# A change to a kernel

A Trainium2 kernel in raw Bass. Each change is traced through the code before it is run; then its result is given, and at the end why.

## The inputs

From the reference program:

~~~python
kernel_name = 'mk_macaron_d1_jaxref_r8_15e8fd'
_drawn_inputs = setup_inputs
def setup_inputs(seed: int=0):
    np.random.seed(seed)
    _w = jnp.asarray
    def _L0_attn_setup():
        import jax, jax.numpy as jnp
        import numpy as np
        D_MODEL = 128
        N_HEADS = 16
        WINDOW = 32
        SEQ = 512
        BATCH = 1
        NEG_INF = -1e+30
        key = jax.random.key(seed)
        ks = jax.random.split(key, 5)
        scale = 0.02
        inp = {'x': jax.random.normal(ks[0], (BATCH, SEQ, D_MODEL), jnp.float32)}
        for i, name in enumerate(['Wq', 'Wk', 'Wv', 'Wo']):
            inp[name] = jax.random.normal(ks[1 + i], (D_MODEL, D_MODEL), jnp.float32) * scale
        for name in ['bq', 'bk', 'bv', 'bo']:
            inp[name] = jnp.zeros((D_MODEL,), jnp.float32)
        return inp
    _L0_attn_in = _L0_attn_setup()
    def _L0_ffn_setup():
        import jax, jax.numpy as jnp
        import numpy as np
        D_MODEL = 128
        D_FF = 512
        NUM_EXPERTS = 8
        key = jax.random.key(seed)
        ks = jax.random.split(key, 8)
        scale_in = 1.0 / np.sqrt(D_MODEL)
        scale_ff = 1.0 / np.sqrt(D_FF)
        x = jax.random.normal(ks[0], (4, 256, D_MODEL), dtype=jnp.float32)
        gate_w = jax.random.uniform(ks[1], (NUM_EXPERTS, D_MODEL), jnp.float32, -scale_in, scale_in)
        gate_b = jax.random.uniform(ks[2], (NUM_EXPERTS,), jnp.float32, -scale_in, scale_in)
        expert_bias = jnp.zeros((NUM_EXPERTS,), dtype=jnp.float32)
        w1 = jax.random.uniform(ks[3], (NUM_EXPERTS, D_MODEL, D_FF), jnp.float32, -scale_in, scale_in)
        b1 = jax.random.uniform(ks[4], (NUM_EXPERTS, D_FF), jnp.float32, -scale_in, scale_in)
        w2 = jax.random.uniform(ks[5], (NUM_EXPERTS, D_FF, D_MODEL), jnp.float32, -scale_ff, scale_ff)
        b2 = jax.random.uniform(ks[6], (NUM_EXPERTS, D_MODEL), jnp.float32, -scale_ff, scale_ff)
        return {'x': x, 'gate_w': gate_w, 'gate_b': gate_b, 'expert_bias': expert_bias, 'w1': w1, 'b1': b1, 'w2': w2, 'b2': b2}
    _L0_ffn_in = _L0_ffn_setup()
    _d = {'L0_attn_x': _L0_attn_in['x'], 'L0_attn_Wq': _L0_attn_in['Wq'], 'L0_attn_bq': _L0_attn_in['bq'], 'L0_attn_Wk': _L0_attn_in['Wk'], 'L0_attn_bk': _L0_attn_in['bk'], 'L0_attn_Wv': _L0_attn_in['Wv'], 'L0_attn_bv': _L0_attn_in['bv'], 'L0_attn_Wo': _L0_attn_in['Wo'], 'L0_attn_bo': _L0_attn_in['bo'], 'L0_ffn_gate_w': _L0_ffn_in['gate_w'], 'L0_ffn_gate_b': _L0_ffn_in['gate_b'], 'L0_ffn_expert_bias': _L0_ffn_in['expert_bias'], 'L0_ffn_w1': _L0_ffn_in['w1'], 'L0_ffn_b1': _L0_ffn_in['b1'], 'L0_ffn_w2': _L0_ffn_in['w2'], 'L0_ffn_b2': _L0_ffn_in['b2']}
    _x0 = _d['L0_attn_x']
    _d['L0_attn_x'] = jax.random.normal(jax.random.fold_in(jax.random.key(seed), 1), (16, 256, 128), dtype=_x0.dtype)
    del _x0
    return _d
def setup_inputs(seed=0):
    import zlib
    import numpy as np
    out = dict(_drawn_inputs(seed))
    spreads = {'L0_attn_bq': (0.0, 0.8),
     'L0_attn_bk': (0.0, 0.8),
     'L0_attn_bv': (0.0, 0.301),
     'L0_attn_bo': (0.0, 0.1),
     'L0_ffn_expert_bias': (0.0, 0.1)}
    factors = {'L0_attn_Wq': 8.0, 'L0_attn_Wk': 8.0, 'L0_attn_Wv': 3.79}
    for name, (base, spread) in spreads.items():
        noise = np.random.default_rng([zlib.crc32(name.encode()), seed]).standard_normal(out[name].shape)
        drawn = base * np.exp(spread * noise) if base else spread * noise
        out[name] = jnp.asarray(drawn.astype(out[name].dtype))
    for name, factor in factors.items():
        out[name] = (out[name] * factor).astype(out[name].dtype)
    return out
~~~

## The kernel

This version passes the check below. Parts that the changes do not touch are left out, as marked.

~~~python
from contextlib import ExitStack
import numpy as np
import concourse.bass as bass
from concourse import mybir
F32 = mybir.dt.float32
BF16 = mybir.dt.bfloat16
I32 = mybir.dt.int32
ALU = mybir.AluOpType
ACT = mybir.ActivationFunctionType
AX = mybir.AxisListType
P = 128
BATCH, SEQ, D = 16, 256, 128
HEADS, HD, WINDOW = 16, 8, 32
EXPERTS, DFF = 8, 512
EPS = 1e-5
NEG = -1e30
TOKENS = BATCH * SEQ
TILES = TOKENS // P
HALF_TILES = TILES // 2
HALF_TOKENS = TOKENS // 2
GROUP = 4
GATES0 = TILES // GROUP
def gates(L, g):
    return g + 1 if L == 0 else GATES0 + 2 * g + 2
GROUPS = TILES // GROUP
FTILES = TILES + EXPERTS - 1
FIRST_TILES = -(-(HALF_TOKENS - EXPERTS * (P - 1)) // P)
FIRST_HALF = HALF_TILES + EXPERTS - 1
TABLE_TILE = 5
EBITS = 3
EDIGITS = 24 // EBITS
EWORDS = -(-FTILES // EDIGITS)
FC = DFF // P
QB = 32
NQB = SEQ // QB
G4 = HEADS // 4
KPAD = QB + SEQ
VW = QB + 4
SCALE = float(HD) ** -0.5
AHEAD = 4
REGION = TOKENS // P + 1
SPARE = EXPERTS * REGION
BLOCKS = SPARE + FTILES - TILES
SEGMENTS = 3 * EXPERTS
RING = 12
EBITS = 3
EDIGITS = 24 // EBITS
EWORDS = -(-FTILES // EDIGITS)
FC = DFF // P
QB = 32
NQB = SEQ // QB
G4 = HEADS // 4
KPAD = QB + SEQ
VW = QB + 4
SCALE = float(HD) ** -0.5
AHEAD = 4
CONSTS = {}
_at = 0
for _name, _n in (("ident", P), ("mask", 2 * QB), ("mask_first", 2 * QB), ("head_col", 4),
                  ("before", P), ("rank_down", EXPERTS), ("tile_steps", TILES), ("tile_ends", HALF_TILES),
# ... lines 61 to 66 left out
N_CONSTS = _at
def constants():
    c = np.zeros((P, N_CONSTS), np.float32)
    def put(name, a):
        at, n = CONSTS[name]
        c[:, at:at + n] = np.broadcast_to(a, (P, n))
# ... lines 73 to 94 left out
    put("segment_expert", np.tile(e, 3)[None, :])
    put("digit", np.tile(float(EXPERTS) ** np.arange(EDIGITS), EWORDS)[None, :])
    return c
ROW = D + 4
NO_TOKEN = TOKENS
def numbers():
    return (P * np.arange(TILES)[None, :] + np.arange(P)[:, None]).astype(np.int32)
def wait(eng, sem, value):
    if isinstance(value, int) and value <= 0:
        return
    eng.wait_ge(sem, value)
class Experts:
    def __init__(self, eng, name):
        self.eng = eng
        self.words = [eng.alloc_register(f"{name}_experts{w}") for w in range(EWORDS)]
    def load(self, table, w):
        self.eng.reg_load(self.words[w], table[0:1, w:w + 1])
    def of(self, J):
        j = J % FTILES
        e = (self.eng.snap(self.words[j // EDIGITS]) // EXPERTS ** (j % EDIGITS)) % EXPERTS
        return self.eng.snap(e, min_val=0, max_val=EXPERTS - 1)
class Chain:
    def __init__(self, eng, sem):
        self.eng, self.sem, self.k = eng, sem, 0
    def mark(self, ins):
        self.k += 1
        return ins.then_inc(self.sem, 1)
    def wait(self):
        self.eng.wait_ge(self.sem, self.k)
    def then(self, ins):
        self.mark(ins)
        self.wait()
def macaron(nc, x, Wq, bq, Wk, bk, Wv, bv, Wo, bo, gate_w, gate_b, expert_bias, w1, b1, w2, b2, consts, ids, out):
    with ExitStack() as ctx:
        def sb(name, shape, dt=F32):
            return ctx.enter_context(nc.sbuf_tensor(name, shape, dt))
        def sem(name):
            return ctx.enter_context(nc.semaphore(name))
        X = sb("X", [P, TILES, D])
        XN = sb("XN", [P, TILES, ROW])
        YG = sb("YG", [P, HALF_TILES, D])
# ... lines 136 to 139 left out
        WQ, WK, WV, WO = (sb(n, [P, D]) for n in ("WQ", "WK", "WV", "WO"))
        BQKV = sb("BQKV", [P, 3])
        BO = sb("BO", [P, D])
        GW = sb("GW", [P, EXPERTS])
        GB = sb("GB", [P, 2, EXPERTS])
        GBS = sb("GBS", [P, EXPERTS])
        C = sb("C", [P, N_CONSTS])
        def const(name):
            at, n = CONSTS[name]
            return C[:, at:at + n]
# ... lines 150 to 155 left out
        BQM = sb("BQM", [P, 4])
        GT = sb("GT", [P, 2, GROUP * D])
        L = sb("L", [P, TILES, EXPERTS])
# ... lines 159 to 202 left out
        IDS = sb("IDS", [P, TILES], I32)
        pads = sb("pads", [P, ROW])
        AN = sb("AN", [P, 2, 2, D])
        AT = sb("AT", [P, 2, SEQ])
        QH = sb("QH", [P, 2, NQB, 4 * QB])
        KS = sb("KS", [P, 2, KPAD])
        WVX = sb("WVX", [P, 4, 3, QB])
        VB = sb("VB", [P, 2, NQB * 2 * G4, VW])
        top = sb("top", [P, G4 * NQB])
        E = sb("E", [P, 2, G4 * NQB, QB])
        PT = sb("PT", [P, 2, G4 * NQB, QB])
        PU = sb("PU", [P, 2, G4 * NQB, QB])
        rden = sb("rden", [P, 2 * G4, 4])
        ON = sb("ON", [P, 2, D])
        OT = sb("OT", [P, SEQ])
        PS = ctx.enter_context(nc.psum_tensor("PS", [P, 8, 512], F32))
        BANK_ACT, BANK_DVE = 6, 7
        GATE_X_B, GATE_L_B = (BANK_ACT, 0), (BANK_DVE, 1)
        TURN_B, QK_B, V_B, O_B = 4, 5, 6, 7
        LOGITS_AT = 2 * G4 * VW
        RANK_AT, COUNT_AT = LOGITS_AT + 2 * EXPERTS, LOGITS_AT + 6 * EXPERTS
        RANK_B, COUNT_B = (2, 3), (5, 4)
        TABLE_AT = 2 * P
        TABLE_IN_O = COUNT_AT + EXPERTS
        XT_B, HA_B, HB_B, Y_B = (0, 1), (2, 3), (4, 5), (6, 7)
        xs_d = [nc.dram_tensor(f"sorted_x{L}", [BLOCKS * P, ROW], F32, kind="Internal").ap() for L in range(2)]
        y_d = nc.dram_tensor("y_by_token", [TOKENS, D], F32, kind="Internal").ap()
        x_d = x.rearrange("b s d -> (b s) d")
        out_d = out.rearrange("b s d -> (b s) d")
        x_loaded = [sem(f"x_loaded{g}") for g in range(GATES0)]
        w_gate = sem("w_gate_loaded")
        w_attention = sem("w_attention_loaded")
# ... lines 235 to 239 left out
        ids_loaded = sem("ids_loaded")
        y_back = [sem(f"y_back{q}") for q in range(GATES0)]
        x_mid = sem("x_after_ffn")
        out_stored = [sem(f"out_stored{h}") for h in range(2)]
        const_ready = sem("const_ready")
        const_half = sem("minus_half_ready")
        bufs_zeroed = sem("bufs_zeroed")
# ... lines 247 to 259 left out
        gl_full = sem("gl_full")
        gl_done = sem("gl_done")
# ... lines 262 to 304 left out
        N_GATE, N_ATTENTION = 5, 7
        block = ctx.enter_context(nc.Block())
        def done(J):
            return AHEAD + J + 1
        def slot_free(J):
            return AHEAD + J - 1
        def lap(J):
            return J // RING * 16
        def y_landed(eng, end):
            for s in range(RING):
                eng.wait_ge(y_scattered[s], 16 * len(range(s, end, RING)))
        @block.sync
        def _(sp):
            x_t = x_d.rearrange("(t p) d -> p t d", p=P)
            y_t = y_d.rearrange("(t p) d -> p t d", p=P)
            out_t = out_d.rearrange("(t p) d -> p t d", p=P)
            for G in range(GATES0):
                tiles = slice(G * GROUP, (G + 1) * GROUP)
                sp.dma_start(X[:, tiles, :], x_t[:, tiles, :]).then_inc(x_loaded[G], 16)
# ... lines 324 to 332 left out
            def store_pads(L):
                sp.wait_ge(pads_known, L + 1)
                for e in range(EXPERTS):
                    row = sp.value_load(pad_row[L][0:1, e:e + 1], min_val=0, max_val=(SPARE - 1) * P)
                    sp.dma_start(xs_d[L][bass.ds(row, P), :], pads[:]).then_inc(pads_stored[L], 16)
# ... lines 338 to 362 left out
            def store_x(b):
                sp.wait_ge(o_read, b + 1)
                sp.dma_start(out_t[:, 2 * b:2 * b + 2, :], X[:, 2 * b:2 * b + 2, :]
                             ).then_inc(out_stored[b * 2 // HALF_TILES], 16)
# ... lines 367 to 391 left out
        def _(pool):
# ... lines 393 to 397 left out
            pool.memset(eps[:], EPS)
            chain.then(pool.memset(minus_half[:], -0.5))
            pool.sem_inc(const_half, 1)
            pool.memset(VB[:], 0.0)
            pool.memset(KS[:], 0.0).then_inc(bufs_zeroed, 1)
            def scatter(L, tiles):
                pool.wait_ge(slots_ready, GROUPS * L + tiles[-1] // GROUP + 1)
                for t in tiles:
                    pool.indirect_dma_start(
                        out=xs_d[L], out_offset=bass.IndirectOffsetOnAxis(ap=slot[L][:, t:t + 1], axis=0),
                        in_=XN[:, t, :], in_offset=None).then_inc(scattered[L][t // HALF_TILES], 16)
            def add_y(J):
                L, j = divmod(J, FTILES)
                if L == 1 and j in (0, FIRST_TILES):
                    pool.wait_ge(out_stored[0 if j == 0 else 1], 16 * BATCH // 2)
                pool.wait_ge(y_ready, done(J))
                pool.indirect_dma_start(
                    out=out_d if L else y_d,
                    out_offset=bass.IndirectOffsetOnAxis(ap=xs[:, J % RING, D:D + 1].bitcast(I32), axis=0),
                    in_=ys[:, J % RING, :], in_offset=None, bounds_check=TOKENS - 1, oob_is_err=False,
                    compute_op=ALU.add if L else ALU.bypass).then_inc(y_scattered[J % RING], 16)
            def rsqrt(first, n):
                tiles = slice(first, first + n)
                chain.then(pool.tensor_tensor(var_eps[:, tiles], mv[:, tiles, 1], eps[:, tiles], ALU.add))
                return pool.tensor_tensor(rstd[:, tiles], var_eps[:, tiles], minus_half[:, tiles], ALU.pow)
            def gate_rsqrt(G, n):
                pool.wait_ge(gate_mv_ready, G + n)
                rsqrt(G * GROUP, n * GROUP).then_inc(gate_rstd_ready, n)
            def normalised(dst, b, k):
                pool.sem_inc(pool_waits, 1)
                chain.then(pool.tensor_tensor(dst, x_of(b), mv[:, k:k + 2, 0:1].broadcast_to([P, 2, D]), ALU.subtract))
                return pool.tensor_tensor(dst, dst, rstd[:, k:k + 2].unsqueeze(2).broadcast_to([P, 2, D]), ALU.mult)
            def x_of(b):
                return X[:, b * 2:b * 2 + 2, :]
            def mask_previous(b, s):
                pool.wait_ge(pt_ready, b + 1)
                wait(pool, pv_full, b - 1)
                pool.tensor_tensor(PU[:, s], PT[:, s], const("previous").unsqueeze(1).broadcast_to([P, G4 * NQB, QB]),
                                   ALU.mult).then_inc(pu_ready, 1)
            def step(b, s, have):
                p = (b - 7) // 2
                if 0 <= p < BATCH // 2:
                    first = p * GROUP + (b + 1) % 2 * 2
                    pool.wait_ge(gn_ready, GATES0 + 2 * p + 2)
                    scatter(1, range(first, first + 2))
                if have(-1):
                    mask_previous(b - 1, 1 - s)
                if have(3) or have(-3):
                    o = 1 - s
                    pool.wait_ge(mv_ready, b - FIRST_STEP)
                    chain.then(rsqrt(4 * o, 4))
                    if have(-3):
                        normalised(XN[:, 2 * b - 6:2 * b - 4, 0:D], b - 3, 4 * o + 2).then_inc(gn_ready, 1)
                    if have(3):
                        wait(pool, at_full, b + 2)
                        normalised(AN[:, o], b + 3, 4 * o).then_inc(an_ready, 1)
            for G in range(4):
                gate_rsqrt(G, 1)
            scatter(0, range(0, 4))
            gate_rsqrt(4, 4)
            for g in range(1, GROUPS):
                scatter(0, range(g * GROUP, (g + 1) * GROUP))
            pool.wait_ge(w_attention, 16 * N_ATTENTION)
            pool.wait_ge(const_ready, 1)
            wv = WV[:].rearrange("p (g r j) -> p r g j", r=4, j=HD)
            for t, sign in enumerate((-1.0, 1.0, 1.0)):
                for r in range(4):
                    pool.tensor_scalar(WVX[:, r, t, :].rearrange("p (g j) -> p g j", j=HD), wv[:, r], sign, None, ALU.mult)
            chain.then(pool.tensor_copy(VB[:, :, :, QB:VW].rearrange("p s m h -> p (s m) h"),
                                        const("quarter_col").unsqueeze(1).broadcast_to([P, 2 * NQB * 2 * G4, 4])))
            pool.sem_inc(weights_turned, 1)
            for h in range(2):
                pool.wait_ge(scattered[0][h], 16 * HALF_TILES)
            for j in range(FTILES):
                for b, at in AHEAD_STEPS:
                    if j == at + 1:
                        straight_step(step, b)
                add_y(j)
            attention_schedule(step, AHEAD_STEPS[-1][0] + 1)
            for b in range(3):
                straight_step(step, LAST_STEP + b)
            for J in range(FTILES, 2 * FTILES):
                add_y(J)
        @block.scalar
        def _(act):
            def setup(*loads):
                for dst, src in loads:
                    act.dma_start(dst, src).then_inc(w_gate, 16)
            setup((C[:], consts), (GW[:], gate_w))
            act.wait_ge(const_half, 1)
            nc.scalar.activation(warm[:], minus_half[:, 0:1], ACT.Identity)
            setup((GB[:, 0, :], gate_b.partition_broadcast(P)), (GB[:, 1, :], expert_bias.partition_broadcast(P)),
                  (BQKV[:, 0:1], bq.rearrange("(p o) -> p o", o=1)))
            act.dma_start(IDS[:], ids).then_inc(ids_loaded, 16)
            e = Experts(act, "act")
            for c in (xt_ready, w2_ready, ha_ready, gt_ready):
                act.sem_inc(c, AHEAD)
            def gate_norm(G):
                act.wait_ge(gate_scale_ready, G + 1)
                for tile in range(G * GROUP, (G + 1) * GROUP):
                    last = nc.scalar.activation(XN[:, tile, 0:D], X[:, tile, :], ACT.Identity,
                                                bias=minus_mean_rstd[:, tile:tile + 1], scale=rstd[:, tile:tile + 1])
                last.then_inc(gn_ready, 1)
            def gate_turned(G, s, n, bank):
                act.wait_ge(gx_full, G + 1)
                act.wait_ge(gl_full, AHEAD + G - 1)
                nc.scalar.copy(GT[:, s, 0:n * D], PS[:, bank, 0:n * D]).then_inc(gt_ready, 1)
            def ffn(L):
                first, end = L * FTILES, (L + 1) * FTILES
                def xte(J):
                    act.wait_ge(xt_full, done(J))
                    act.wait_ge(hb_full, slot_free(J))
                    nc.scalar.copy(xT[:, J % 2, :], PS[:, XT_B[J % 2], 0:P]).then_inc(xt_ready, 1)
                def relu(J):
                    s, expert = J % 2, e.of(J)
                    act.wait_ge(ha_full, done(J))
                    for c in range(FC // 2):
                        last = nc.scalar.activation(hT[:, s, c, :], PS[:, HA_B[s], c * P:(c + 1) * P], ACT.Relu,
                                                    bias=B1[:, bass.ds(expert, 1), c])
                    last.then_inc(ha_ready, 1)
# ... lines 518 to 529 left out
                relu(first)
                for J in range(first, end):
                    j = J + 1 - first
                    if j == FIRST_TILES:
                        act.wait_ge(route_ready, 2 * L + 2)
                    if j == FIRST_TILES or j % EDIGITS == 0 and FIRST_TILES < j < FTILES:
                        e.load(experts_of[2 * L + 1], j // EDIGITS)
                    if J + 2 < end:
                        xte(J + 2)
                    if J + 1 < end:
                        relu(J + 1)
                        place_w2(J + 1)
                act.sem_inc(act_phase, 1)
            def at_copy(b, s):
                act.wait_ge(at_full, b + 1)
                wait(act, v_full, b - 1)
                nc.scalar.copy(AT[:, s, :], PS[:, TURN_B, 0:SEQ]).then_inc(at_ready, 1)
            def qk_copy(b, s):
                act.wait_ge(qk_full, b + 1)
                wait(act, s_full, b - 1)
                for h in range(4):
                    nc.scalar.activation(QH[:, s, :, h * QB:(h + 1) * QB],
                                         PS[:, QK_B, 0:SEQ].rearrange("p (k q) -> p k q", q=QB), ACT.Identity,
                                         bias=BQM[:, h:h + 1], scale=const("head_col")[:, h:h + 1])
                nc.scalar.activation(KS[:, s, QB:KPAD], PS[:, QK_B, SEQ:2 * SEQ], ACT.Identity,
                                     bias=BQKV[:, 1:2]).then_inc(qk_ready, 1)
            def copy_previous(b, s):
                act.wait_ge(s_full, b + 1)
                wait(act, pt_ready, b - 1)
                nc.scalar.copy(E[:, s], PS[:, 0:G4, :].rearrange("p g (m w k) -> p (g m) w k", w=2, k=QB)[:, :, 0, :]
                               ).then_inc(s_half, 1)
            def exp(b, s):
                act.wait_ge(s_ready, b + 1)
                e2 = E[:, s].rearrange("p m k -> p (m k)")
                nc.scalar.activation(e2, e2, ACT.Exp, scale=SCALE).then_inc(e_ready, 1)
            def gate_copy(b, s, beside):
                act.wait_ge(gx_full, GATES0 + b + 1)
                if beside:
                    act.wait_ge(ot_full, b + 3)
                act.wait_ge(gl_full, AHEAD + GATES0 + b - 1)
                nc.scalar.copy(GT[:, s, 0:2 * D], PS[:, TURN_B, SEQ:2 * SEQ]).then_inc(gt_ready, 1)
            def ot_bias(b):
                act.wait_ge(ot_full, b + 1)
                wait(act, o_full, b)
                nc.scalar.activation(OT[:], PS[:, TURN_B, 0:SEQ], ACT.Identity, bias=BQKV[:, 2:3]).then_inc(ot_ready, 1)
            def values(b, s):
                act.wait_ge(v_full, b + 1)
                wait(act, pv_full, b - 1)
                for r in range(4):
                    rows = slice(32 * r, 32 * r + 32)
                    last = nc.scalar.copy(VB[rows, s, :, r * HD:(r + 1) * HD],
                                          PS[rows, V_B, :].rearrange("p (m j) -> p m j", j=HD))
                last.then_inc(v_ready, 1)
            def step(b, s, have):
                if have(2):
                    at_copy(b + 2, s)
                if have(0):
                    values(b, s)
                if have(1):
                    copy_previous(b + 1, 1 - s)
                if have(0):
                    exp(b, s)
                if have(2):
                    qk_copy(b + 2, s)
                if have(-3):
                    gate_copy(b - 3, 1 - s, have(-1))
                if have(-1):
                    ot_bias(b - 1)
            for h in range(2):
                first, end = 4 * h, 4 * h + 4
                gate_norm(first)
                gate_norm(first + 1)
                for G in range(first, end):
                    gate_turned(G, G % 2, GROUP, GATE_X_B[G % 2])
                    if G + 2 < end:
                        gate_norm(G + 2)
            act.wait_ge(w_ffn, 64)
            nc.scalar.mul(B2[:], B2[:], 0.5).then_inc(b2_halved, 1)
            act.sem_inc(act_phase, 1)
            ffn(0)
            act.wait_ge(w_attention, 16 * N_ATTENTION)
            act.wait_ge(weights_turned, 1)
            act.wait_ge(bufs_zeroed, 1)
            attention_schedule(step)
            act.sem_inc(act_phase, 1)
            ffn(1)
        @block.vector
        def _(dve):
            chain = Chain(dve, dve_step)
            e = Experts(dve, "dve")
            for c in (w1_ready, hb_ready, y_ready, gl_done):
                dve.sem_inc(c, AHEAD)
            def prepare_constants():
                def repeated(name, n):
                    return const(name).unsqueeze(1).broadcast_to([P, n, 2 * QB])
                def blocks(mask, at, n):
                    return mask[:, at * 2 * QB:(at + n) * 2 * QB].rearrange("p (m k) -> p m k", k=2 * QB)
                dve.wait_ge(w_gate, 16 * N_GATE)
                nc.vector.tensor_copy(repeated_b[:], const("repeated"))
                nc.vector.tensor_copy(before_b[:], const("before"))
                nc.vector.tensor_copy(region_b[:], const("region"))
                nc.vector.tensor_tensor(GBS[:], GB[:, 0, :], GB[:, 1, :], ALU.add)
                nc.vector.tensor_copy(blocks(mask_b, 0, 1), repeated("mask_first", 1))
                nc.vector.tensor_copy(blocks(mask_b, 1, NQB - 1), repeated("mask", NQB - 1))
                nc.vector.tensor_scalar(BQM[:], const("head_col"), BQKV[:, 0:1], None,
                                        ALU.mult).then_inc(const_ready, 1)
            def statistics(k, n):
                dve.sem_inc(norm_waits, 1)
                for t in range(k, k + n):
                    last = nc.vector.bn_aggr(mv[:, t, :], stats[:, t, :])
                return last
            def tile_statistics(tile, k):
                return nc.vector.bn_stats(stats[:, k, :], X[:, bass.ds(tile, 1), :].rearrange("p o d -> p (o d)"))
            def group_statistics(G):
                dve.wait_ge(x_loaded[G], 16)
                for tile in range(G * GROUP, (G + 1) * GROUP):
                    last = nc.vector.bn_stats(stats[:, tile, :], X[:, tile, :])
                chain.then(last)
                statistics(G * GROUP, GROUP).then_inc(gate_mv_ready, 1)
            def gate_scale(G, n):
                dve.wait_ge(gate_rstd_ready, G + n)
                tiles = slice(G * GROUP, (G + n) * GROUP)
                nc.vector.scalar_tensor_tensor(out=minus_mean_rstd[:, tiles], in0=mv[:, tiles, 0], scalar=-1.0,
                                               in1=rstd[:, tiles], op0=ALU.mult, op1=ALU.mult
                                               ).then_inc(gate_scale_ready, n)
            def gate_logits(G, tile, n, bank, at=2 * D):
                dve.wait_ge(gl_full, AHEAD + G + 1)
                nc.vector.tensor_tensor(
                    L[:, bass.ds(tile, n), :], PS[:, bank, at:at + n * EXPERTS].rearrange("p (t e) -> p t e", t=n),
                    GBS[:].unsqueeze(1).broadcast_to([P, n, EXPERTS]), ALU.add).then_inc(gl_done, 1)
            routing = Chain(dve, route_step)
            group_shape = [P, GROUP, EXPERTS]
            def route_top(L, g):
                dve.wait_ge(gl_done, AHEAD + gates(L, g))
                routing.mark(nc.vector.tensor_reduce(r_max[:], L_of(g), AX.X, ALU.max))
            def L_of(g):
                return L[:, g * GROUP:(g + 1) * GROUP, :]
            def route_tied(g):
                routing.wait()
                routing.mark(nc.vector.tensor_tensor(r_a[:], L_of(g), r_max[:].unsqueeze(2).broadcast_to(group_shape),
                                                     ALU.is_ge))
            def route_order():
                routing.wait()
                routing.mark(nc.vector.tensor_tensor(
                    r_b[:], r_a[:], const("rank_down").unsqueeze(1).broadcast_to(group_shape), ALU.mult))
            def route_first():
                routing.wait()
                routing.mark(nc.vector.tensor_reduce(r_top[:], r_b[:], AX.X, ALU.max))
# ... lines 678 to 682 left out
            def route_choice(L, g):
                route_top(L, g)
                route_tied(g)
                route_order()
                route_first()
                route_onehot(g)
            def route_own(L, g, bank, at):
                dve.wait_ge(rank_full, GROUPS * L + g + 1)
                return routing.mark(nc.vector.tensor_tensor(
                    r_c[:], PS[:, bank, at:at + GROUP * EXPERTS].rearrange("p (t e) -> p t e", e=EXPERTS),
                    onehot[:, g * GROUP:(g + 1) * GROUP, :], ALU.mult))
            def route_slot(L, g):
                routing.wait()
                nc.vector.tensor_reduce(slot[L][:, g * GROUP:(g + 1) * GROUP], r_c[:], AX.X, ALU.max
                                        ).then_inc(slots_ready, 1)
            def read_half(L, bank, at):
                dve.wait_ge(counted, 2 * L + 1)
                chain.mark(nc.vector.tensor_copy(r_half[:], PS[:, bank, at:at + EXPERTS]))
            def half_tiles():
                shape = [P, EXPERTS, HALF_TILES]
                chain.wait()
                counts = r_half[:].unsqueeze(2).broadcast_to(shape)
                nc.vector.tensor_copy(seg_block[:, 0], const("region"))
                chain.mark(nc.vector.tensor_tensor(
                    r_full[:], counts, const("tile_ends").unsqueeze(1).broadcast_to(shape), ALU.is_ge))
                chain.then(nc.vector.tensor_tensor(
                    r_steps[:, :, 0:HALF_TILES], counts,
                    const("tile_steps")[:, 0:HALF_TILES].unsqueeze(1).broadcast_to(shape), ALU.is_gt))
                nc.vector.tensor_reduce(r_tiles[:, 0], r_steps[:, :, 0:HALF_TILES], AX.X, ALU.add)
                chain.then(nc.vector.tensor_reduce(seg_n[:, 0], r_full[:], AX.X, ALU.add))
                nc.vector.tensor_tensor(seg_n[:, 1], r_tiles[:, 0], seg_n[:, 0], ALU.subtract)
                nc.vector.tensor_tensor(seg_block[:, 1], seg_n[:, 0], const("region"), ALU.add)
                chain.mark(nc.vector.tensor_tensor(seg_block[:, 2], r_tiles[:, 0], const("region"), ALU.add))
            def read_all(L, bank, at):
                dve.wait_ge(counted, 2 * L + 2)
                chain.mark(nc.vector.tensor_copy(r_all[:], PS[:, bank, at:at + EXPERTS]))
# ... lines 719 to 727 left out
            def segment_ends(n):
                chain.wait()
                shape = [P, n, EXPERTS, EXPERTS]
                earlier = const("earlier_expert").rearrange("p (e f) -> p e f", e=EXPERTS)
                chain.then(nc.vector.tensor_tensor(
                    seg_pre[:, 0:n], seg_n[:, 0:n].unsqueeze(2).broadcast_to(shape),
                    earlier.unsqueeze(1).broadcast_to(shape), ALU.mult))
                chain.mark(nc.vector.tensor_reduce(seg_end[:, 0:n], seg_pre[:, 0:n], AX.X, ALU.add))
                for k in range(1, n):
                    chain.wait()
                    chain.mark(nc.vector.tensor_scalar(seg_end[:, k], seg_end[:, k],
                                                       seg_end[:, k - 1, EXPERTS - 1:EXPERTS], None, ALU.add))
            def segment_of_tile(n):
                m = n * EXPERTS
                ends, counts, blocks = (a[:].rearrange("p k e -> p (k e)")[:, 0:m] for a in (seg_end, seg_n, seg_block))
                chain.wait()
                nc.vector.tensor_scalar(seg_over[:, 0:m], ends, const("tile_number"), None, ALU.is_le)
                chain.then(nc.vector.tensor_tensor(seg_first[:, 0:m], ends, counts, ALU.subtract))
                nc.vector.tensor_scalar(seg_begun[:, 0:m], seg_first[:, 0:m], const("tile_number"), None, ALU.is_le)
                nc.vector.tensor_tensor(seg_step[:, 0:m], blocks, seg_first[:, 0:m], ALU.subtract)
                chain.then(nc.vector.tensor_scalar(seg_base[:], seg_over[:, m - 1:m], float(SPARE - TILES),
                                                   const("tile_number"), ALU.mult, ALU.add))
                chain.then(nc.vector.tensor_tensor(seg_in[:, 0:m], seg_begun[:, 0:m], seg_over[:, 0:m], ALU.subtract))
                nc.vector.tensor_tensor(seg_own[:, 0, 0:m], seg_in[:, 0:m], seg_step[:, 0:m], ALU.mult)
                chain.mark(nc.vector.tensor_tensor(seg_own[:, 1, 0:m], seg_in[:, 0:m],
                                                   const("segment_expert")[:, 0:m], ALU.mult))
            def tile_table(n):
                chain.wait()
                chain.then(nc.vector.tensor_reduce(seg_sum[:], seg_own[:, :, 0:n * EXPERTS], AX.X, ALU.add))
                nc.vector.tensor_copy(table[:, 1:2], seg_sum[:, 1:2])
                chain.then(nc.vector.tensor_tensor(table[:, 0:1], seg_sum[:, 0:1], seg_base[:], ALU.add))
                dve.sem_inc(table_full, 1)
            def read_table(k, bank, at):
                dve.wait_ge(table_turned, k + 1)
                n = EWORDS * EDIGITS
                nc.vector.tensor_copy(block_of[k][0:1, :], PS[0:1, bank, at:at + n])
                chain.mark(nc.vector.tensor_tensor(
                    r_digits[0:1].rearrange("p w k -> p (w k)"), PS[0:1, bank, at + n:at + 2 * n],
                    const("digit")[0:1, :], ALU.mult))
            def expert_words(k):
                chain.wait()
                chain.then(nc.vector.tensor_reduce(r_words[0:1], r_digits[0:1], AX.X, ALU.add))
                chain.then(nc.vector.tensor_copy(experts_of[k][0:1, :], r_words[0:1]))
                dve.sem_inc(route_ready, 1)
            def place_w1(J):
                expert = e.of(J)
                nc.vector.tensor_copy(w1s[:, J % 2, :], W1[:, bass.ds(expert, 1), :].rearrange("p o f -> p (o f)")
                                      ).then_inc(w1_ready, 1)
# ... lines 776 to 781 left out
            def ffn(L, meanwhile):
                first, end = L * FTILES, (L + 1) * FTILES
                def relu(J):
                    s, expert = J % 2, e.of(J)
# ... lines 786 to 801 left out
                relu(first)
                for J in range(first, end):
                    meanwhile(J - first)
                    j = J + 2 - first
                    if j == FIRST_TILES or j % EDIGITS == 0 and FIRST_TILES < j < FTILES:
                        e.load(experts_of[2 * L + 1], j // EDIGITS)
                    if J + 2 < end:
                        place_w1(J + 2)
                    if J + 1 < end:
                        relu(J + 1)
                    add_b2(J)
# ... lines 813 to 818 left out
            def pack(b, s):
                sc = PS[:, 0:G4, :].rearrange("p g (m w k) -> p (g m) w k", w=2, k=QB)
                dve.wait_ge(s_half, b + 1)
                nc.vector.tensor_tensor(E[:, s], E[:, s], sc[:, :, 1, :], ALU.max).then_inc(s_read, 1)
            def row_max(b, s):
                dve.wait_ge(s_read, b + 1)
                dve.sem_inc(norm_waits, 1)
                chain.mark(nc.vector.tensor_reduce(top[:], E[:, s], AX.X, ALU.max))
            def subtract_max(b, s):
                chain.wait()
                nc.vector.tensor_tensor(E[:, s], E[:, s], top[:].unsqueeze(2).broadcast_to([P, G4 * NQB, QB]),
                                        ALU.subtract).then_inc(s_ready, 1)
            def turn(b, s):
                dve.wait_ge(e_ready, b + 1)
                wait(dve, pv_full, b - 1)
                nc.vector.transpose(PT[:, s], E[:, s]).then_inc(pt_ready, 1)
# ... lines 835 to 848 left out
            def step(b, s, have):
                if have(0):
                    pack(b, s)
                    row_max(b, s)
                slots = (b - 6) // 2 if b % 2 == 0 and 0 <= b - 6 else None
                choice = (b - 5) // 2 if b % 2 and 0 <= b - 5 else None
                if have(-4):
                    dve.wait_ge(gl_full, AHEAD + GATES0 + b - 3)
                if have(-2):
                    residual(b - 2)
# ... lines 859 to 864 left out
                if have(-4):
                    gate_logits(GATES0 + b - 4, (b - 4) * 2, 2, O_B, LOGITS_AT)
                if have(4):
                    add_ffn(b + 4)
                if slots is not None:
                    route_slot(1, slots)
                if choice is not None:
                    route_top(1, choice)
                if have(0):
                    subtract_max(b, s)
                if choice is not None:
                    route_tied(choice)
                if have(4):
                    dve.wait_ge(x_mid, b + 5)
                    dve.sem_inc(norm_waits, 1)
                    for t in range(2):
                        last = tile_statistics((b + 4) * 2 + t, 4 * s + t)
                if choice is not None:
                    route_order()
                if have(-2):
                    dve.wait_ge(o_read, b - 1)
                    dve.sem_inc(norm_waits, 1)
                    for t in range(2):
                        last = tile_statistics((b - 2) * 2 + t, 4 * s + 2 + t)
                if choice is not None:
                    route_first()
                if have(4) or have(-2):
                    chain.then(last)
                    wait(dve, an_ready, min(b + 3, BATCH))
                    if have(-4):
                        dve.wait_ge(gn_ready, GATES0 + b - 3)
                    first, end = 0 if have(4) else 2, 4 if have(-2) else 2
                    statistics(4 * s + first, end - first).then_inc(mv_ready, 1)
                if choice is not None:
                    route_onehot(choice)
                if have(-1):
                    normalise(b - 1)
                if have(0):
                    turn(b, s)
                if b == COUNT_STEP:
                    half_tiles()
                    segment_ends(1)
                if b == COUNT_STEP + 1:
                    segment_of_tile(1)
                    tile_table(1)
                if b == COUNT_STEP + 2:
                    expert_words(2)
            group_statistics(0)
            group_statistics(1)
            gate_scale(0, 1)
            group_statistics(2)
            gate_scale(1, 1)
            group_statistics(3)
            gate_scale(2, 1)
            prepare_constants()
            gate_scale(3, 1)
            dve.wait_ge(ids_loaded, 16)
            nc.vector.tensor_copy(XN[:, :, D:D + 1].bitcast(I32), IDS[:].unsqueeze(2))
            nc.vector.memset(XN[:, :, D + 1:ROW], 0.0)
            group_statistics(4)
            for G in range(GATES0):
                gate_logits(G, G * GROUP, GROUP, GATE_L_B[G % 2])
                route_choice(0, G)
                if G == 0:
                    group_statistics(5)
                route_own(0, G, RANK_B[G % 2], 0)
                route_slot(0, G)
                if G == 0:
                    group_statistics(6)
                    group_statistics(7)
                if G == 1:
                    gate_scale(4, 4)
                if G == 3:
                    read_half(0, COUNT_B[0], 0)
                    half_tiles()
                    segment_ends(1)
                    segment_of_tile(1)
                    tile_table(1)
                    read_table(0, COUNT_B[0], TABLE_AT)
                    expert_words(0)
            read_all(0, COUNT_B[1], 0)
            chain.wait()
            dve.sem_inc(dve_phase, 1)
            begin_ffn(0)
            dve.wait_ge(b2_halved, 1)
            def rest_of_tables(L, j):
                if j == 1:
                    all_tiles(L)
                if j == 2:
                    segment_ends(3)
                if j == 3:
                    segment_of_tile(3)
                if j == 4:
                    tile_table(3)
                if j == TABLE_TILE + 1:
                    expert_words(2 * L + 1)
            def beside_first(j):
                rest_of_tables(0, j)
                for b, at in AHEAD_STEPS:
                    if j == at:
                        straight_step(step, b)
            ffn(0, beside_first)
            dve.sem_inc(dve_phase, 1)
            attention_schedule(step, AHEAD_STEPS[-1][0] + 1)
            begin_ffn(1)
            dve.wait_ge(counted, 4)
            route_own(1, GROUPS - 1, O_B, RANK_AT)
            route_slot(1, GROUPS - 1)
            read_all(1, O_B, COUNT_AT)
            chain.wait()
            dve.sem_inc(dve_phase, 1)
            ffn(1, lambda j: rest_of_tables(1, j))
        @block.tensor
        def _(pe):
            for c in (xt_full, ha_full, hb_full, y_full, gl_full):
                pe.sem_inc(c, AHEAD)
            def mm(*a, **k):
                return nc.tensor.matmul(*a, skip_group_check=True, **k)
            def gate_turn(G, tile, n, bank, at=0):
                pe.wait_ge(gn_ready, G + 1)
                for t in range(n):
                    last = nc.tensor.transpose(PS[:, bank, at + t * P:at + (t + 1) * P], XN[:, tile + t, 0:D], ident)
                last.then_inc(gx_full, 1)
            def gate_mm(G, s, n, bank, at=2 * D):
                pe.wait_ge(gt_ready, AHEAD + G + 1)
                for t in range(n):
                    last = mm(PS[:, bank, at + t * EXPERTS:at + (t + 1) * EXPERTS], GT[:, s, t * P:(t + 1) * P],
                              GW[:], start=True, stop=True)
                last.then_inc(gl_full, 1)
            def rank(L, g, bank, at):
                pe.wait_ge(oh_ready, GROUPS * L + g + 1)
                own = onehot[:, g * GROUP:(g + 1) * GROUP, :].rearrange("p t e -> p (t e)")
                n = GROUP * EXPERTS
                mm(PS[:, bank, at:at + n], before_b[:], own, start=True, stop=False)
                for t in range(g * GROUP):
                    mm(PS[:, bank, at:at + n], ones_b[:], onehot[:, t, :].unsqueeze(1).broadcast_to([P, GROUP, EXPERTS]),
                       start=False, stop=False)
# ... lines 1002 to 1005 left out
            def count(n, bank, at):
                for t in range(n):
                    last = mm(PS[:, bank, at:at + EXPERTS], ones_b[:], onehot[:, t, :], start=(t == 0), stop=(t == n - 1))
                last.then_inc(counted, 1)
            def turn_table(k, bank, at):
                pe.wait_ge(table_full, k + 1)
                n = EWORDS * EDIGITS
                for c in range(2):
                    last = mm(PS[0:1, bank, at + c * n:at + (c + 1) * n], table[:, c:c + 1], ident[:, 0:n],
                              start=True, stop=True)
                last.then_inc(table_turned, 1)
            def ffn(L, between):
                first, end = L * FTILES, (L + 1) * FTILES
                def turn_x(J):
                    pe.wait_ge(xs_loaded[J % RING], lap(J) + 16)
                    nc.tensor.transpose(PS[:, XT_B[J % 2], 0:P], xs[:, J % RING, 0:D], ident).then_inc(xt_full, 1)
# ... lines 1022 to 1045 left out
                between()
                for J in range(first, end):
                    if J + 2 < end:
                        turn_x(J + 2)
                    if J + 1 < end:
                        up(J + 1)
                    down(J)
# ... lines 1053 to 1057 left out
            def project_qk(b, s):
                pe.wait_ge(at_ready, b + 1)
                mm(PS[:, QK_B, 0:SEQ], WQ[:], AT[:, s, :], start=True, stop=True)
                mm(PS[:, QK_B, SEQ:2 * SEQ], WK[:], AT[:, s, :], start=True, stop=True).then_inc(qk_full, 1)
# ... lines 1062 to 1098 left out
            def turn_o(b):
                pe.wait_ge(on_ready, b + 1)
                for t in range(2):
                    last = nc.tensor.transpose(PS[:, TURN_B, t * P:(t + 1) * P], ON[:, t, :], ident)
                last.then_inc(ot_full, 1)
            def project_o(b):
                pe.wait_ge(ot_ready, b + 1)
                for t in range(2):
                    mm(PS[:, O_B, t * D:(t + 1) * D], ident[:, 0:1].broadcast_to([P, P]), BO[:], start=True, stop=False)
                    last = mm(PS[:, O_B, t * D:(t + 1) * D], OT[:, t * P:(t + 1) * P], WO[:],
                              start=False, stop=True)
                last.then_inc(o_full, 1)
            def step(b, s, have):
                if have(-3) and (have(-2) or have(-4)):
                    pe.wait_ge(o_read, b - 2)
                if have(-5) and (have(-2) or have(-4)):
                    pe.wait_ge(gl_done, AHEAD + GATES0 + b - 4)
                if have(-2):
                    pe.wait_ge(on_ready, b - 1)
                    project_o(b - 2)
                if b % 2 == 0 and 0 <= b - 6:
                    rank(1, (b - 6) // 2, O_B, RANK_AT)
                if b == COUNT_STEP:
                    count(HALF_TILES, O_B, COUNT_AT)
                if b == COUNT_STEP + 2:
                    turn_table(2, O_B, TABLE_IN_O)
                if have(-4):
                    gate_mm(GATES0 + b - 4, s, 2, O_B, LOGITS_AT)
                if have(2):
                    wait(pe, ot_ready, b - 1 if have(-2) else 0)
                    turn_a(b + 2, s)
                if have(1):
                    scores(b + 1, 1 - s)
                if have(-1):
                    if have(-2):
                        pe.wait_ge(o_read, b - 1)
                    if have(-4):
                        pe.wait_ge(gl_done, AHEAD + GATES0 + b - 3)
                    wait(pe, on_ready, b - 1 if have(-2) else 0)
                    weigh(b - 1, 1 - s)
                if have(2):
                    wait(pe, qk_ready, b + 2 if have(1) else 0)
                    project_qk(b + 2, s)
                if have(1):
                    pe.wait_ge(at_ready, b + 2)
                    wait(pe, v_ready, b + 1 if have(0) else 0)
                    project_v(b + 1, 1 - s)
                if have(-3):
                    if have(2):
                        pe.wait_ge(at_ready, b + 3)
                    elif have(-2):
                        pe.wait_ge(ot_ready, b - 1)
                    else:
                        pe.wait_ge(gt_ready, AHEAD + GATES0 + b - 3)
                    gate_turn(GATES0 + b - 3, 2 * b - 6, 2, TURN_B, SEQ)
                if have(-1):
                    if have(2):
                        pe.wait_ge(at_ready, b + 3)
                    elif have(-2):
                        pe.wait_ge(ot_ready, b - 1)
                    turn_o(b - 1)
            pe.wait_ge(w_gate, 16 * N_GATE)
            pe.wait_ge(const_ready, 1)
            def gate_group(G):
                pe.wait_ge(gt_ready, AHEAD + G - 1)
                gate_turn(G, G * GROUP, GROUP, GATE_X_B[G % 2])
            def gate_product(G):
                pe.wait_ge(gl_done, AHEAD + G - 1)
                gate_mm(G, G % 2, GROUP, GATE_L_B[G % 2])
            def gate_rank(G):
                rank(0, G, RANK_B[G % 2], 0)
                if G == 3:
                    count(HALF_TILES, COUNT_B[0], 0)
                if G == 7:
                    count(TILES, COUNT_B[1], 0)
            for h in range(2):
                first, end = 4 * h, 4 * h + 4
                gate_group(first)
                gate_product(first)
                for G in range(first, end):
                    if G + 1 < end:
                        gate_group(G + 1)
                        gate_product(G + 1)
                    gate_rank(G)
                if h == 0:
                    turn_table(0, COUNT_B[0], TABLE_AT)
            pe.wait_ge(w_ffn, 64)
            pe.wait_ge(act_phase, 1)
            pe.wait_ge(dve_phase, 1)
            ffn(0, lambda: None)
            pe.wait_ge(y_ready, done(FTILES - 1))
            pe.wait_ge(act_phase, 2)
            pe.wait_ge(dve_phase, 2)
            pe.wait_ge(w_attention, 16 * N_ATTENTION)
            pe.wait_ge(weights_turned, 1)
            attention_schedule(step)
            pe.wait_ge(gl_done, AHEAD + GATES0 + BATCH)
            pe.wait_ge(act_phase, 3)
            def last_ranks():
                rank(1, GROUPS - 1, O_B, RANK_AT)
                count(TILES, O_B, COUNT_AT)
                pe.wait_ge(dve_phase, 3)
            ffn(1, last_ranks)
FIRST_STEP, LAST_STEP = -4, BATCH + 4
AHEAD_STEPS = ((-4, 32), (-3, 33), (-2, 35))
COUNT_STEP = 13
def straight_step(step, b):
    step(b, b % 2, lambda k: 0 <= b + k < BATCH)
def attention_schedule(step, first=FIRST_STEP):
    for b in range(first, LAST_STEP):
        straight_step(step, b)
_INS = ["L0_attn_x", "L0_attn_Wq", "L0_attn_bq", "L0_attn_Wk", "L0_attn_bk", "L0_attn_Wv", "L0_attn_bv",
        "L0_attn_Wo", "L0_attn_bo", "L0_ffn_gate_w", "L0_ffn_gate_b", "L0_ffn_expert_bias", "L0_ffn_w1",
        "L0_ffn_b1", "L0_ffn_w2", "L0_ffn_b2"]
def kernel(**inputs):
    import concourse.bacc as bacc
    from concourse.bass_utils import run_bass_kernel_spmd
    nc = bacc.Bacc("TRN2", target_bir_lowering=False, num_devices=1)
    arrays, args = {}, []
    for name, a in [(n, inputs[n]) for n in _INS] + [("constants", constants()), ("numbers", numbers())]:
        a = np.asarray(a)
        if name == "L0_ffn_gate_w":
            a = a.T
        if name == "L0_ffn_b1":
            a = a.reshape(EXPERTS, FC, P).transpose(2, 0, 1)
        a = np.ascontiguousarray(a)
        arrays[f"in_{name}"] = a
        args.append(nc.dram_tensor(f"in_{name}", a.shape, mybir.dt.from_np(a.dtype), kind="ExternalInput").ap())
    args.append(nc.dram_tensor("out_x", (BATCH, SEQ, D), F32, kind="ExternalOutput").ap())
    macaron(nc, *args)
    r = run_bass_kernel_spmd(nc, [arrays], core_ids=[0])
    return r.results[0]["out_x"]
~~~

## The check

Each version is built for the chip and then run in the instruction-level simulator with its race detector on. The run must end, and the outputs must be finite and agree with the reference within bounds. A version can fail by a data race, a semaphore race, a deadlock, NaN or inf, wrong values, a read of memory that it has not written, or a refusal by the build. The simulator fills memory that was never written with NaN and refuses most reads of bytes that still belong to an earlier tile.

## Change 1, to the kernel above

~~~diff
--- before.py
+++ after.py
@@ -453,9 +453,10 @@
                         normalised(AN[:, o], b + 3, 4 * o).then_inc(an_ready, 1)
             for G in range(4):
                 gate_rsqrt(G, 1)
-            scatter(0, range(0, 4))
+            for g in range(2):
+                scatter(0, range(g * GROUP, (g + 1) * GROUP))
             gate_rsqrt(4, 4)
-            for g in range(1, GROUPS):
+            for g in range(2, GROUPS):
                 scatter(0, range(g * GROUP, (g + 1) * GROUP))
             pool.wait_ge(w_attention, 16 * N_ATTENTION)
             pool.wait_ge(const_ready, 1)
@@ -595,14 +596,12 @@
                     gate_copy(b - 3, 1 - s, have(-1))
                 if have(-1):
                     ot_bias(b - 1)
-            for h in range(2):
-                first, end = 4 * h, 4 * h + 4
-                gate_norm(first)
-                gate_norm(first + 1)
-                for G in range(first, end):
-                    gate_turned(G, G % 2, GROUP, GATE_X_B[G % 2])
-                    if G + 2 < end:
-                        gate_norm(G + 2)
+            gate_norm(0)
+            gate_norm(1)
+            for G in range(GATES0):
+                gate_turned(G, G % 2, GROUP, GATE_X_B[G % 2])
+                if G + 2 < GATES0:
+                    gate_norm(G + 2)
             act.wait_ge(w_ffn, 64)
             nc.scalar.mul(B2[:], B2[:], 0.5).then_inc(b2_halved, 1)
             act.sem_inc(act_phase, 1)
@@ -921,25 +920,29 @@
             dve.wait_ge(ids_loaded, 16)
             nc.vector.tensor_copy(XN[:, :, D:D + 1].bitcast(I32), IDS[:].unsqueeze(2))
             nc.vector.memset(XN[:, :, D + 1:ROW], 0.0)
-            group_statistics(4)
+            gate_logits(0, 0, GROUP, GATE_L_B[0])
             for G in range(GATES0):
-                gate_logits(G, G * GROUP, GROUP, GATE_L_B[G % 2])
                 route_choice(0, G)
                 if G == 0:
+                    group_statistics(4)
+                if G == 1:
                     group_statistics(5)
+                    group_statistics(6)
+                    group_statistics(7)
+                if G == 3:
+                    gate_scale(4, 4)
+                elif G + 1 < GATES0:
+                    gate_logits(G + 1, (G + 1) * GROUP, GROUP, GATE_L_B[(G + 1) % 2])
                 route_own(0, G, RANK_B[G % 2], 0)
                 route_slot(0, G)
-                if G == 0:
-                    group_statistics(6)
-                    group_statistics(7)
-                if G == 1:
-                    gate_scale(4, 4)
                 if G == 3:
                     read_half(0, COUNT_B[0], 0)
                     half_tiles()
                     segment_ends(1)
                     segment_of_tile(1)
                     tile_table(1)
+                    gate_logits(4, 4 * GROUP, GROUP, GATE_L_B[0])
+                if G == 4:
                     read_table(0, COUNT_B[0], TABLE_AT)
                     expert_words(0)
             read_all(0, COUNT_B[1], 0)
@@ -1158,7 +1161,6 @@
                         pe.wait_ge(ot_ready, b - 1)
                     turn_o(b - 1)
             pe.wait_ge(w_gate, 16 * N_GATE)
-            pe.wait_ge(const_ready, 1)
             def gate_group(G):
                 pe.wait_ge(gt_ready, AHEAD + G - 1)
                 gate_turn(G, G * GROUP, GROUP, GATE_X_B[G % 2])
@@ -1171,17 +1173,21 @@
                     count(HALF_TILES, COUNT_B[0], 0)
                 if G == 7:
                     count(TILES, COUNT_B[1], 0)
-            for h in range(2):
-                first, end = 4 * h, 4 * h + 4
-                gate_group(first)
-                gate_product(first)
-                for G in range(first, end):
-                    if G + 1 < end:
-                        gate_group(G + 1)
-                        gate_product(G + 1)
-                    gate_rank(G)
-                if h == 0:
+            gate_group(0)
+            gate_group(1)
+            gate_product(0)
+            pe.wait_ge(const_ready, 1)
+            for G in range(GATES0):
+                if G + 1 < GATES0 and G != 3:
+                    gate_product(G + 1)
+                gate_rank(G)
+                if G == 3:
+                    gate_group(4)
+                    gate_group(5)
+                    gate_product(4)
                     turn_table(0, COUNT_B[0], TABLE_AT)
+                elif G + 2 < GATES0 and G != 2:
+                    gate_group(G + 2)
             pe.wait_ge(w_ffn, 64)
             pe.wait_ge(act_phase, 1)
             pe.wait_ge(dve_phase, 1)
~~~

### Trace

1. Hunks in order.
 - Pool: `scatter(0, ...)` for groups 0 and 1 now precedes `gate_rsqrt(4, 4)`; the loop then starts at 2. Semaphores: slots_ready, gate_mv_ready, gate_rstd_ready.
 - Scalar: two half loops become one over G 0..7, `gate_norm(G + 2)` after each `gate_turned(G)`. XN, GT, banks 6/0; gate_scale_ready, gx_full, gl_full, gt_ready.
 - Vector: `gate_logits(G + 1)` moves ahead of `route_own(0, G)`, statistics 4 to 7 move, `gate_scale(4, 4)` moves from G=1 to G=3, logits 4 after `tile_table(1)`, table read at G=4. L, banks 7/1, 2/3, 5; gl_done, gl_full.
 - Tensor: `const_ready` wait moves after product 0.
 - Tensor: group G+2 turns ahead, with a break at G=3. Banks 6/0, 7/1, 2/3, 5, 4.

2. Pool. `scatter(0, range(4, 8))` waits slots_ready >= 0 + 7//4 + 1 = 2. Vector gives the second slots_ready in its G=1 trip. Does that trip need anything of `gate_rsqrt(4, 4)`? `gate_scale(4, 4)` waits gate_rstd_ready >= 8, but it now sits in the G=3 trip, after that slot. `gate_rsqrt(4, 4)` waits gate_mv_ready >= 8, met by statistics 4 (G=0) and 5, 6, 7 (G=1). No cycle between Pool and Vector alone. The scattered rows' columns D..ROW are written by Vector before the loop, ahead of slots_ready.

3. Tensor before const_ready. gate_group(0) reads XN and `ident`, gate_product(0) reads GT and GW. `ident` and GW come by DMA, closed by `pe.wait_ge(w_gate, 16 * N_GATE)`. `before_b` is written by Vector in prepare_constants, and rank(0) comes after the const_ready wait. Closed.

4. Bank reuse in the first trips. gate_group(0) fills bank 6, gate_group(1) bank 0. gate_group(2) rewrites bank 6 after gt_ready >= 4+2-1 = 5, and gt_ready starts at AHEAD = 4, so gate_turned(0) has read bank 6. gate_product(2) rewrites bank 7 after gl_done >= 5, meaning gate_logits(0) is complete. gate_turned(2) rewrites GT[:, 0] after gl_full >= 5, meaning product 0 has completed. Rank banks: rank(2) rewrites bank 2; its onehot follows route_slot(0, 0), whose `routing.wait()` needs route_own(0, 0) complete. route_onehot is partly left out, but the chain before it is printed. No hazard here.

5. Scalar sequence, run by hand. norm0, norm1, turned0, norm2, turned1, norm3, turned2, norm4, turned3, norm5, and so on. In the old form the first half stopped at norm3, because `G + 2 < end` used end = 4; norm4 came only after turned3. Now norm4 is ahead of turned3. `gate_norm(4)` begins with `act.wait_ge(gate_scale_ready, G + 1)`, value 5.

6. Who brings gate_scale_ready to 5? The printed increments are in gate_scale, by n. Calls with n=1 for groups 0, 1, 2, 3 give 4. The fifth comes from `gate_scale(4, 4)`, to 8, which Vector issues in trip G=3 after `route_choice(0, 3)`. Question: does Vector reach that point without turned3?

7. Vector sequence: logits0; G=0: choice0, stats4, logits1, own0, slot0; G=1: choice1, stats5..7, logits2, own1, slot1; G=2: choice2, logits3, own2, slot2; G=3: choice3, gate_scale(4, 4). logits3 waits `gl_full >= AHEAD + G + 1` = 4+3+1 = 8. gl_full starts at 4 (Tensor's `sem_inc`), and gate_mm adds one per product, so 8 needs product 3.

8. Tensor sequence: group0, group1, product0; G=0: product1, rank0, group2; G=1: product2, rank1, group3; G=2: product3. gate_mm(3) waits `gt_ready >= AHEAD + G + 1` = 8. gt_ready starts at 4 and gate_turned adds one each: turned0 gives 5, turned1 gives 6, turned2 gives 7, turned3 gives 8.

9. Is turned2 reached, so that the stop is really at norm4? turned2 waits gx_full >= 3 (group2: gn_ready >= 3 from norm2) and gl_full >= 4+2-1 = 5 (product 0). Both are met. gt_ready is 7. Scalar then issues norm4 and waits for gate_scale_ready >= 5 while it is 4.

10. Closing the loop: Scalar norm4 needs gate_scale(4, 4). Vector cannot issue it before logits3, which needs gl_full 8. Tensor's product 3 needs gt_ready 8. That needs turned3, behind norm4 on Scalar. Each wait sits in its engine's own instruction stream, and per the Trainium skill's architecture page each engine has its own stream and they meet only through semaphores, so nothing can step around it. Could another gt_ready or gate_scale_ready increment slip in? gt_ready is otherwise raised by gate_copy, in attention, after all of this on Scalar. gate_scale_ready has no other printed increment, and Vector's left-out begin_ffn runs later than the gate loop.

11. Did the old order avoid it by the lines given? There gate_scale(4, 4) stood at G=1, before logits2 and logits3 on Vector, and Scalar took norm4 only after turned3. The moves of both sides together close the cycle.

12. Remaining places, briefly. Trip G=3 on Tensor: rank3, count to bank 5, group4 (gt_ready >= 7), group5 (gt_ready >= 8), product4 (gl_done >= 7), turn_table into bank 5 after table_full >= 1. Vector's read_half of bank 5 precedes tile_table in its chain. logits4 waits gl_full >= 9, which product4 supplies without the table. These are consistent but lie beyond the stop. No new operand or tensor shape appears, so the build has no new operand rule to refuse.

13. Weighing: races in the first trips close by gt_ready, gl_done, gl_full and the routing chain. The four-part cycle gate_scale_ready 5, gl_full 8, gt_ready 8, turned3 does not depend on timing or data. Pool also stays at slots_ready >= 3 for group 2. The forecast is a deadlock in the layer 0 gate, with Scalar at gate_norm(4), Vector at gate_logits(3) and Tensor at gate_mm(3).

Verdict before the run: it deadlocks (chance of passing: 2 in 100).

### Result

The version failed with a data race.

~~~text
RaceCondition: Single-core race (core 0)
READ(GBS) without proper synchronization with prior op WRITE(GBS) which is DVE instruction #39, but this READ is only synchronized with DVE instructions through #34.
Prior Instruction I-6129 : DVE TensorTensor out=[dt.float32@GBS_set:[[8, 128], [1, 8]]] in=[dt.float32@GB_set:[[16, 128], [1, 8]], dt.float32@GB_set+8:[[16, 128], [1, 8]]] op=AluOpType.add 
Current Instruction I-6139 : DVE TensorTensor wait:S[gl_full]>=5 out=[dt.float32@L_set:[[256, 128], [1, 32]]] in=[dt.float32@PS_set+3840:[[4096, 128], [1, 32]], dt.float32@GBS_set:[[8, 128], [0, 4], [1, 8]]] op=AluOpType.add  update:S[gl_done]++1
~~~

## Trying a fix

The message names `gate_logits(0, ...)` on Vector, waiting `gl_full>=5`, whose read of `GBS` is ordered only through DVE #34. By count, #34 is the last `bn_aggr` of `group_statistics(3)`; #39 writes `GBS` in `prepare_constants`. Before the change, Tensor waited `const_ready` ahead of product 0, so `gl_full` carried #39. Moving that wait after `gate_product(0)` removed this order. Vector needs its own `const_ready` wait, raised by the constants' last instruction; this keeps Tensor's early product. Behind the race stands step 10's cycle: Scalar's `gate_norm(4)` needs `gate_scale(4, 4)`, placed behind `gate_logits` 3 on Vector. While Scalar takes `gate_norm(4)` ahead of `gate_turned(3)`, that scale must precede those logits. Issuing it at G=2 keeps the single Scalar loop, and Pool's needs, two slots and eight statistics, are supplied by G=1.

~~~diff
--- before.py
+++ after.py
@@ -921,4 +921,5 @@
             nc.vector.tensor_copy(XN[:, :, D:D + 1].bitcast(I32), IDS[:].unsqueeze(2))
             nc.vector.memset(XN[:, :, D + 1:ROW], 0.0)
+            dve.wait_ge(const_ready, 1)
             gate_logits(0, 0, GROUP, GATE_L_B[0])
             for G in range(GATES0):
@@ -930,7 +931,7 @@
                     group_statistics(6)
                     group_statistics(7)
-                if G == 3:
+                if G == 2:
                     gate_scale(4, 4)
-                elif G + 1 < GATES0:
+                if G + 1 < GATES0 and G != 3:
                     gate_logits(G + 1, (G + 1) * GROUP, GROUP, GATE_L_B[(G + 1) % 2])
                 route_own(0, G, RANK_B[G % 2], 0)
~~~

The new wait covers #39 for every later `GBS` read and depends only on earlier Vector work. At G=2, `gate_scale(4, 4)` waits for Pool, which needs `slots_ready` 2 and `gate_mv_ready` 8, both already given. Scalar then passes `gate_norm(4)`, `gt_ready` reaches 8, and product 3 follows. Groups 4 and 5 and the delayed table read also close by hand. The left-out routing and SP lines are the remaining risk, so a pass is likely. Chance of passing: 85 in 100.

The patched version passed the check.

The run confirms that the patched version passes; it was not run on a chip. The added wait orders the `GBS` read, and the earlier `gate_scale(4, 4)` opens the cycle, so the patch cures the fault; neither hunk was run alone. "removed this order" names only half: `group_statistics(4)`, moved too, had also ordered the read. Given up is the place of `gate_scale(4, 4)` at G=3: logits 3 now come behind Pool's `gate_rsqrt(4, 4)`. No other place to mend shows.

## Why change 1 failed

The deciding rule is the checker's, as the message shows it: a read on Vector must be synchronised past the earlier write, even when both run on the same engine.

Two things protected the first logits before the change. One was Tensor's `const_ready` wait ahead of its products. The other was `group_statistics(4)`, which stood before `gate_logits(0, ...)`: its `chain.then(last)` makes Vector wait for one of its own instructions issued after the GBS write. Either would have been enough, and the change removed both.

The added `dve.wait_ge(const_ready, 1)` is a real dependency. On a chip harm looks unlikely. The Trainium skill's VectorE page says a same-engine read-after-write can be stale, but that one intervening Vector operation removed it in the measured cases. Six stand between here: two masks, BQM, `gate_scale(3, 1)`, the copy into XN and the memset. The chip was not run.

The trace in hindsight. Step 3 stopped short. It checked, rightly, what Tensor reads before the moved `const_ready` wait (XN, `ident`, GT, GW), and `before_b` after it, and wrote "Closed". It never asked which other engine relied on that wait through `gl_full`. `gate_logits` prints its `GBS[:]` operand and its only wait, and `prepare_constants` prints the write with no chain mark, so the gap was visible. Step 1 noted that statistics 4 moved, but no step asked what the `chain.then` inside it had ordered for `gate_logits(0, ...)`. Step 13's claim that the early races close was therefore false.

The deadlock in steps 5 to 10 recounts correctly as a second, later fault. That it stops was not run, because the race was reported first and the patched version mends both together. It lacks the cycle because `gate_scale(4, 4)` now comes before logits 3 on Vector.

To carry over. When a wait is moved later on one engine, list every semaphore that engine raises between the old and new place, and check whether waiters on those values, including the engine that wrote the data, relied on the moved wait for their operands. When a helper that contains a wait is moved, ask the same of the instructions that it used to precede.
